# A change to a kernel

A Trainium2 kernel in raw Bass. Each change is traced through the code before it is run; then its result is given, and at the end why.

## The inputs

The reference program's inputs, by name, type and shape:

~~~text
x: float32 [6250, 256]
src: int32 [106250]
dst: int32 [106250]
L0_gnn_W_root: float32 [256, 256]
L0_gnn_W_neigh: float32 [256, 256]
L0_gnn_b: float32 [256]
L0_ffn_router_w1: float32 [256, 128]
L0_ffn_router_b1: float32 [128]
L0_ffn_router_w2: float32 [128, 6]
L0_ffn_router_b2: float32 [6]
L0_ffn_expert_w1: float32 [6, 256, 256]
L0_ffn_expert_b1: float32 [6, 256]
L0_ffn_expert_w2: float32 [6, 256, 256]
L0_ffn_expert_b2: float32 [6, 256]
L0_ffn_expert_w3: float32 [6, 256, 256]
L0_ffn_expert_b3: float32 [6, 256]
~~~

## The kernel

This version passes the check below. Parts that the changes do not touch are left out, as marked.

~~~python
from contextlib import ExitStack
import concourse.bass as bass
from concourse import mybir
F32 = mybir.dt.float32
F16 = mybir.dt.float16
I32 = mybir.dt.int32
I16 = mybir.dt.int16
U32 = mybir.dt.uint32
ALU = mybir.AluOpType
ACT = mybir.ActivationFunctionType
AX_X = mybir.AxisListType.X
P = 128
EPS = 1e-5
SQUARES = 6
HOTS = 6
BANKS = 4
LAG = 3
OFFS = 8
TOP_PAD = 8
GROUP = 4
ALL_ONE = dict(allow_small_or_imprecise_dtypes=True)
class Count:
    def __init__(self):
        self.n = 0
    def up(self, by=1):
        self.n += by
        return self.n
def gnn_moe_kernel(nc, x, src, dst, w_root, w_neigh, b_gnn, rw1, rb1, rw2, rb2,
                   ew1, eb1, ew2, eb2, ew3, eb3, out):
    N, D = x.shape
    E = src.shape[0]
    NE, _, HID = ew1.shape
    RH = rw1.shape[1]
    KD = D // P
    KH = HID // P
    NB = -(-N // P)
    LAST = N - (NB - 1) * P
    FULL, TAIL = divmod(E, P)
    T = FULL + (TAIL > 0)
    C = 8
    TC = -(-T // C)
    TW = C * TC
    R8 = 8
    RT = P // R8
    GG = -(-((TC * P + 2 * NB * (R8 - 1)) // R8) // P)
    HI = GG * R8
    NT = ((E + NB * (R8 - 1)) // R8 + NB * (RT - 1)) // RT
    NTR = -(-NT // R8) * R8
    SPARE_ROW = NTR * RT
    TJ = -(-NT // P)
    W1 = D + 2
    W2 = 2 * D
    CODE = 256
    HALF = 1024
    SLOTS = 24
    BT = 13
    MR = 14
    BY_POOL = (0, 3)
    FIRST = 12
    DIGIT = 64
    ROWS_T = TC + 2
    BY_ACT = 10
    CH = 7
    NCH = -(-NB // CH)
    HD = 3
    HR, XS = 2, 3
    YB, YG, XR = 4, 6, 4
    SPREAD = 150
    AHEAD = 6
    with ExitStack() as ctx:
        def sb(name, shape, dt=F32):
            return ctx.enter_context(nc.sbuf_tensor(name, shape, dt))
        def sem(name):
            return ctx.enter_context(nc.semaphore(name))
        def flat(a):
            return a.rearrange("p c b -> p (c b)")
        xn_table = nc.dram_tensor("xn_table", [NB * P, D], F32, kind="Internal").ap()
        h_table = nc.dram_tensor("h_table", [NB * P, D], F32, kind="Internal").ap()
        edge_list = nc.dram_tensor("edge_list", [SPARE_ROW + C * GG * P, R8], F32, kind="Internal").ap()
        block_of = nc.dram_tensor("block_of", [1, P * TJ], I32, kind="Internal").ap()
        node = sb("node", [P, NB, D])
# ... lines 82 to 95 left out
        def take(n):
            nonlocal taken
            taken += n
            assert taken <= NB * D
            return free[:, taken - n:taken]
# ... lines 101 to 112 left out
        earlier = take(TC // 2).bitcast(F16)
# ... lines 114 to 116 left out
        def take_cb(n=NB):
            return take(C * n).rearrange("p (c b) -> p c b", c=C)
        nrow, cum, row0, before, move, whole_rows = (take_cb() for _ in range(6))
# ... lines 120 to 122 left out
        hot = graph[:, 0:HOTS * P].rearrange("p (r m) -> p r m", m=P)
        idx = graph[:, HOTS * P:HOTS * P + NT].bitcast(U32)
        local = graph[:, HOTS * P + NT:HOTS * P + NT + NTR]
        offs = graph[0:1, HOTS * P + NT + NTR:HOTS * P + NT + NTR + P * TJ].bitcast(I32)
        iota = sb("iota", [P, P])
        ident = sb("ident", [P, P])
        below = sb("below", [P, P])
        ones = sb("ones", [P, P])
# ... lines 131 to 145 left out
        wg = late[:, 0:2 * KD * D].rearrange("p (k n) -> p k n", n=D)
        tmp = late[:, 2 * KD * D:4 * KD * D].rearrange("p (a n) -> p a n", a=2)
        lhs = late[:, 4 * KD * D:6 * KD * D].rearrange("p (a n) -> p a n", a=2)
        bg = late[0:1, 6 * KD * D:6 * KD * D + D]
# ... lines 150 to 155 left out
        ps = [ctx.enter_context(nc.psum_tensor(f"ps{i}", [P, 512], F32)) for i in range(8)]
        at = 0
        def carve_sort(n):
            nonlocal at
            at += n
            return big[:, at - n:at]
# ... lines 162 to 184 left out
        NG = len(groups)
        cut = [0, 4, 7, 10, NG]
        chunks = [range(groups[i][0], groups[j - 1][-1] + 1) for i, j in zip(cut, cut[1:])]
        NS = len(chunks)
        tiles_in = [(2 * P * len(c) + NE * (P - 1)) // P for c in chunks]
        tile0 = [sum(tiles_in[:s]) for s in range(NS + 1)]
        XT = tile0[-1]
        CB, CT = max(len(c) for c in chunks), max(tiles_in)
        assert CT <= P
        W12 = KD * HID + KH * HID + 2 * KH
        REC = W12 + KH * D + D
# ... lines 196 to 218 left out
        NBR = 2 * NE * KH + 1
# ... lines 220 to 246 left out
        WR = 3
# ... lines 248 to 261 left out
        y_table = [nc.dram_tensor(f"y_table{s}", [c * P, D], F32, kind="Internal").ap() for s, c in enumerate(tiles_in)]
# ... lines 263 to 314 left out
        s_one = sem("ones_set")
        s_row = [sem(f"row_in_{i}") for i in range(SLOTS)]
        s_hot = [sem(f"edge_hot_made_{i}") for i in (1, 2)]
        s_sum = [sem(f"tile_summed_{i}") for i in (1, 2)]
# ... lines 319 to 322 left out
        s_rP = sem("root_product")
        s_rA = sem("root_kept")
# ... lines 325 to 380 left out
        N_EDGE_DMA = 2 + 2 * (TAIL > 0)
        slot_i, low3, lane_i = bucket_i, other_i, bucket_f.bitcast(I32)
        def across(a, t0, n, m):
            return a[:, t0:t0 + n, :].unsqueeze(2).to_broadcast([P, n, m // 2, 2])
        def counted(n, m):
            return iota_h[:, 0:m].rearrange("p (m q) -> p m q", q=2).unsqueeze(1).to_broadcast([P, n, m // 2, 2])
        def paired(a):
            return a.rearrange("p t (m q) -> p t m q", q=2)
        def sp_edges(e):
            for t, a, n in ((src_i, src, 1), (dst_i, dst, 2)):
                e.dma_start(t[:, 0:FULL], a[0:P * FULL].rearrange("(p t) -> p t", p=P)).then_inc(s_edges, 16)
                if TAIL:
                    e.wait_ge(s_pads, n)
                    e.dma_start(t[0:TAIL, FULL:T], a[P * FULL:E].rearrange("(p t) -> p t", t=1)).then_inc(s_edges, 16)
            e.dma_start(wg[:, 0:KD, :], w_root.rearrange("(k p) n -> p k n", p=P)).then_inc(s_wg, 16)
            e.dma_start(wg[:, KD:2 * KD, :], w_neigh.rearrange("(k p) n -> p k n", p=P)).then_inc(s_wg, 16)
            e.dma_start(bg[:, :], b_gnn.rearrange("(a n) -> a n", a=1)).then_inc(s_wg, 16)
            e.wait_ge(s_const, 5)
            e.dma_start(edge_list[0:SPARE_ROW, :].rearrange("(p k) a -> p (k a)", p=P),
                        local[:, :]).then_inc(s_zeroed, 16)
            for n, (a, z) in enumerate(((0, FIRST), (FIRST, NB))):
                e.wait_ge(s_digit, 2)
                for h in range(2):
                    e.dma_start(hot_t[TC + h:TC + h + 1, a:z, :], digits[a:z, h, :]).then_inc(s_based[n], 16)
            e.wait_ge(s_xpad, 1)
            e.dma_start(node[:, 0:NB - 1, :], x[0:(NB - 1) * P, :].rearrange("(b p) d -> p b d", p=P)).then_inc(s_x, 16)
            e.dma_start(node[0:LAST, NB - 1, :], x[(NB - 1) * P:N, :]).then_inc(s_x, 16)
            e.wait_ge(s_seg, 1)
            e.dma_start(block_of.rearrange("a (p j) -> p (a j)", p=P), seg_i[:, :]).then_inc(s_offs, 16)
            e.wait_ge(s_offs, 16)
            e.dma_start(offs[:, :], block_of).then_inc(s_offs, 16)
        def pool_edges(e):
            e.iota(iota[:, :], [[1, P]], base=0, channel_multiplier=0, **ALL_ONE).then_inc(s_const, 1)
            e.iota(seg_k[:, :], [[1, TJ]], base=0, channel_multiplier=TJ, **ALL_ONE).then_inc(s_const, 1)
            e.iota(rownum[:, :], [[P, GG]], base=0, channel_multiplier=1, **ALL_ONE).then_inc(s_const, 1)
            e.memset(ones[:, :], 1.0).then_inc(s_const, 1)
            e.memset(local[:, :], 0.0).then_inc(s_const, 1)
            e.memset(ident[:, :], 0.0).then_inc(s_const, 1)
            e.iota(far[:, :], [[CODE, NT - T]], base=0, channel_multiplier=CODE * ((N - NT + T) // P),
# ... lines 420 to 429 left out
            for h, weight in ((0, float(DIGIT)), (1, 1.0)):
                e.wait_ge(s_earlier, 2 + h)
                e.affine_select(out=earlier[0:ROWS_T, :], in_=earlier[0:ROWS_T, :], compare_op=ALU.not_equal,
                                fill=weight, base=-(TC + h), pattern=[[0, TC]],
                                channel_multiplier=1).then_inc(s_earlier, 1)
            e.iota(minus, [[-1, NB]], base=0, channel_multiplier=0, **ALL_ONE).then_inc(s_minus_b, 1)
            e.wait_ge(s_bucket, 3)
            for b in range(NB):
# ... lines 438 to 458 left out
        def pe_edges(e):
# ... lines 460 to 472 left out
            e.wait_ge(s_nrow, 2)
            e.matmul(ps[4][0:NB, 0:C], below[0:NB, 0:NB], small_t[0:NB, 3, :], start=True, stop=True).then_inc(s_row0, 1)
            e.matmul(ps[5][:, 0:C * NB], ones[0:NB, :], flat(nrow_wide)[0:NB, :], start=True, stop=True).then_inc(s_row0, 1)
            e.wait_ge(s_earlier, 4)
            for b in range(NB):
# ... lines 478 to 506 left out
        def act_edges(e):
            for i in range(2):
                e.wait_ge(s_bkt_t, i + 1)
                e.activation(bucket_t[0:TC, i * 512:(i + 1) * 512], ps[i][0:TC, :], ACT.Copy).then_inc(s_bkt_c, 1)
            e.wait_ge(s_minus_b, 1)
            e.wait_ge(s_bucket, 3)
            made = 0
            for b in range(NB):
                if b % 5 not in BY_POOL:
# ... lines 516 to 520 left out
                    if b >= MR:
                        e.wait_ge(s_pick, 2 * (b - MR + 1))
                    e.activation(mask[b % MR], aside[made % 2], ACT.Relu, bias=ones[:, 0:1], scale=-1.0).then_inc(s_maska, 1)
            e.wait_ge(s_code, 1)
            for k in range(TW // BT):
# ... lines 526 to 536 left out
        def act_low(e, c):
            e.wait_ge(s_sorted, (c + 1) * TC // BT)
            if c >= 2:
                e.wait_ge(s_list, c - 1)
            e.activation(lowpart[:, c % 2, :], ps[4 + c % 2][:, HI:2 * HI], ACT.Copy).then_inc(s_lowp, 1)
        def dve_edges(e):
            e.memset(src_i[:, FULL:TW], NB * P).then_inc(s_pads, 1)
            e.memset(dst_i[:, FULL:TW], 0).then_inc(s_pads, 1)
            e.wait_ge(s_const, 1)
            e.tensor_copy(iota_h, iota[:, :]).then_inc(s_wide, 1)
            e.wait_ge(s_edges, 16 * N_EDGE_DMA)
            e.tensor_scalar(bucket_i, src_i, 7, None, ALU.logical_shift_right).then_inc(s_bucket, 1)
# ... lines 549 to 590 left out
            e.tensor_tensor(nrow_wide[0:NB, :, :], ident[0:NB, 0:NB].unsqueeze(1).to_broadcast([NB, C, NB]),
                            fill_t.unsqueeze(2).to_broadcast([NB, C, NB]), ALU.mult).then_inc(s_nrow, 1)
            e.wait_ge(s_v, v.up())
            e.tensor_scalar(need_i, need_i, 3, None, ALU.logical_shift_right).then_inc(s_v, 1)
# ... lines 595 to 604 left out
            e.tensor_tensor(base_i[0:NB, :].rearrange("p (c n) -> p c n", c=C),
                            base_t[0:NB, :].rearrange("p (c n) -> p c n", c=C),
                            off_t.unsqueeze(2).to_broadcast([NB, C, P]), ALU.add).then_inc(s_v, 1)
            e.wait_ge(s_v, v.up())
            e.tensor_scalar(digit_i[0][0:NB, :], base_i[0:NB, :], 6, None, ALU.logical_shift_right).then_inc(s_v, 1)
# ... lines 610 to 632 left out
            e.wait_ge(s_v, v.up())
            e.tensor_copy(high, bucket_i.unsqueeze(2).to_broadcast([P, TW, 2])).then_inc(s_v, 1)
            e.wait_ge(s_v, v.up())
            e.tensor_scalar(bucket_i, dst_i, 3, 8, ALU.bitwise_and, ALU.logical_shift_left).then_inc(s_v, 1)
# ... lines 637 to 646 left out
            e.wait_ge(s_v, v.n)
            e.tensor_copy(low, low_h.unsqueeze(2).to_broadcast([P, TW, 2])).then_inc(s_v, 1)
            v.up()
            for b in range(NB):
# ... lines 651 to 668 left out
            e.wait_ge(s_v, v.up())
            e.tensor_copy(lane_of, lane_i.unsqueeze(2).to_broadcast([P, TW, 2])).then_inc(s_v, 1)
            e.tensor_tensor(col_of, slot_i.unsqueeze(2).to_broadcast([P, TW, 2]),
                            low3.unsqueeze(2).to_broadcast([P, TW, 2]), ALU.add).then_inc(s_v, 1)
            e.wait_ge(s_v, v.up(2))
            e.memset(before[:, 0, :], 0.0).then_inc(s_v, 1)
# ... lines 675 to 691 left out
            e.wait_ge(s_v, v.up())
            e.tensor_tensor(move, before, start_f.unsqueeze(1).to_broadcast([P, C, NB]), ALU.add).then_inc(s_v, 1)
            e.wait_ge(s_v, v.up())
            e.tensor_tensor(move, move, row0, ALU.subtract).then_inc(s_v, 1)
# ... lines 696 to 707 left out
            e.tensor_copy(code_f, high[:, :, 0]).then_inc(s_code, 1)
            e.memset(node[:, NB - 1, :], 0.0).then_inc(s_xpad, 1)
            e.wait_ge(s_wide, 1)
            for k in range(TW // BT):
# ... lines 712 to 723 left out
                for i, part, u in ((0, high, BY_ACT), (1, low, 0)):
                    e.tensor_tensor(paired(hot_col[:, r, u:BT, i, :]), paired(is_col[:, r, u:BT, :]),
                                    across(part, k * BT + u, BT - u, HI), ALU.mult).then_inc(s_hcold, 1)
                if t == 1 and c:
                    dve_list(e, c - 1)
                if t == 3:
                    dve_rows(e, c)
            dve_list(e, C - 1)
            e.tensor_tensor(seen, end_f.unsqueeze(1).to_broadcast([P, TJ, NB]),
                            seg_k[:, :].unsqueeze(2).to_broadcast([P, TJ, NB]), ALU.is_le).then_inc(s_v, 1)
            e.wait_ge(s_v, v.up())
            e.tensor_reduce(seg[:, :], seen, AX_X, ALU.add).then_inc(s_v, 1)
            e.wait_ge(s_v, v.up())
            e.tensor_scalar(seg[:, :], seg[:, :], float(NB - 1), None, ALU.min).then_inc(s_v, 1)
            e.wait_ge(s_v, v.up())
            e.tensor_scalar(seg_i[:, :], seg[:, :], float(W2), None, ALU.mult).then_inc(s_seg, 1)
        def dve_list(e, c):
            e.wait_ge(s_lowp, c + 1)
            e.scalar_tensor_tensor(lists[:, c, :], ps[4 + c % 2][:, 0:HI], float(HALF), lowpart[:, c % 2, :],
                                   ALU.mult, ALU.add).then_inc(s_list, 1)
        def dve_rows(e, c):
            shape = [P, GG, NB + 1]
            a = passed[c % 2]
            if c == 0:
                e.wait_ge(s_const, 3)
            e.tensor_tensor(a, row_at[:, c, :].unsqueeze(1).to_broadcast(shape),
                            rownum[:, :].unsqueeze(2).to_broadcast(shape), ALU.is_le).then_inc(s_v, 1)
            e.wait_ge(s_v, v.up())
            e.tensor_tensor(a, a, jump[:, c, :].unsqueeze(1).to_broadcast(shape), ALU.mult).then_inc(s_v, 1)
            e.wait_ge(s_v, v.up())
            e.tensor_reduce(dest_f[:, c, :], a, AX_X, ALU.add).then_inc(s_v, 1)
            e.wait_ge(s_v, v.up())
            e.tensor_tensor(dest[:, c, :], dest_f[:, c, :], rownum[:, :], ALU.add).then_inc(s_dest, 1)
        def sp_nodes(e):
            e.wait_ge(s_scat, 16 * C * GG)
            e.wait_ge(s_dest, C)
            e.dma_start(loaded_tiles[:, 0:whole, :],
                        tiles_of[0:whole * P, :].rearrange("(j p) q -> p j q", p=P)).then_inc(s_lists, 16)
            if rest:
                e.dma_start(loaded_tiles[0:rest, whole, :], tiles_of[whole * P:NT, :]).then_inc(s_lists, 16)
            for i in XN_ORDER:
                b0, b1 = i * CH, min(NB, i * CH + CH)
                e.wait_ge(*xn_made(b1 - 1))
                e.dma_start(xn_table[b0 * P:b1 * P, :].rearrange("(b p) d -> p b d", p=P),
                            node[:, b0:b1, :]).then_inc(s_xnout, 16)
        BY_SCALE = (1, 4)
        XN_ORDER = (0, 1, 2, 3, 4, 5, 6)
        assert NCH == len(XN_ORDER)
        def xn_made(b):
            if b // CH in BY_SCALE:
                return s_xna, sum(1 for a in range(b + 1) if a // CH in BY_SCALE)
            return s_xn, sum(1 for a in range(b + 1) if a // CH not in BY_SCALE)
        def act_nodes(e):
            e.wait_ge(s_var, 1)
            e.activation(nsc[:, 1, :], nsc[:, 0, :], ACT.Sqrt).then_inc(s_root, 1)
            e.wait_ge(s_minus, 1)
            for b in range(NB):
                if b // CH in BY_SCALE:
                    e.activation(node[:, b, :], node[:, b, :], ACT.Identity, bias=nsc[:, 2, b:b + 1],
                                 scale=rstd[:, b:b + 1]).then_inc(s_xna, 1)
        def dve_rsqrt(e, b0, n):
            var, root, quot = (nsc[:, i, b0:b0 + n] for i in range(3))
            e.reciprocal(quot, root).then_inc(s_v, 1)
            e.wait_ge(s_v, v.up())
            e.tensor_tensor(quot, quot, var, ALU.mult).then_inc(s_v, 1)
            e.wait_ge(s_v, v.up())
            e.tensor_tensor(root, root, quot, ALU.add).then_inc(s_v, 1)
            e.wait_ge(s_v, v.up())
            e.tensor_scalar(root, root, 0.5, None, ALU.mult).then_inc(s_v, 1)
            e.wait_ge(s_v, v.up())
            e.reciprocal(rstd[:, b0:b0 + n], root).then_inc(s_v, 1)
            e.wait_ge(s_v, v.up())
        def dve_nodes(e):
            e.wait_ge(s_x, 32)
            for b in range(NB):
                e.bn_stats(stats[:, b, :], node[:, b, :]).then_inc(s_v, 1)
            e.wait_ge(s_v, v.up(NB))
            for b in range(NB):
# ... lines 802 to 807 left out
            for b in range(NB):
                if b // CH not in BY_SCALE:
                    e.tensor_scalar(node[:, b, :], node[:, b, :], mv[:, b, 0:1], rstd[:, b:b + 1], ALU.subtract,
                                    ALU.mult).then_inc(s_xn, 1)
            e.wait_ge(s_listT, 1)
            e.wait_ge(s_sorted, TW // BT)
            for i in range(-(-TJ // per)):
                a, z = i * 512, min(NT, (i + 1) * 512)
                e.tensor_copy(ci[:, a:z], ps[i][:, 0:z - a]).then_inc(s_v, 1)
                v.up()
# ... lines 818 to 827 left out
            e.wait_ge(s_v, v.up())
            e.tensor_scalar(local[:, 0:NT], cl, -1.0, None, ALU.add).then_inc(s_v, 1)
            e.wait_ge(s_idx, 1)
            e.wait_ge(s_v, v.up())
# ... lines 832 to 836 left out
        STRIDE = NT // (NB + 2)
        def beside(k):
            return k // STRIDE if k % STRIDE == 0 and k // STRIDE <= NB else None
        def rows_in(k, i):
            if i == 0:
                return 16 * (k // SLOTS + 1)
            ring = SLOTS - SQUARES
            return 16 * (len(range(k % ring, NT, SLOTS)) + k // ring + 1)
        def pool_pass(e, i):
            table, ring = ((xn_table, SLOTS), (h_table, SLOTS - SQUARES))[i]
            if i == 0:
                e.wait_ge(s_idx, 1)
                e.wait_ge(s_xnout, 16 * NCH)
                e.wait_ge(s_one, 1)
            else:
                e.wait_ge(s_hout, 16 * NCH)
                e.wait_ge(s_mP, NB)
            for k in range(NT):
                slot = k % ring
                if k >= ring:
                    e.wait_ge(s_sum[i], k - ring + 1)
                row = rows2[:, slot, :] if i else rows1[:, slot, 0:D]
                e.indirect_dma_start(out=row, out_offset=None, in_=table,
                                     in_offset=bass.IndirectOffsetOnAxis(ap=idx[:, k:k + 1], axis=0)
                                     ).then_inc(s_row[slot], 16)
                if i and k == AHEAD:
                    e.wait_ge(s_mclr, NB)
                    e.iota(lane_no, [[0, 1]], base=0, channel_multiplier=1, **ALL_ONE).then_inc(s_pad, 1)
                    e.memset(logits, -1e30).then_inc(s_pad, 1)
        def act_pass(e, i):
            for k in range(NT):
                if i:
                    ring = SLOTS - SQUARES
                    slot, sq = k % ring, ring + k % SQUARES
                    e.wait_ge(s_row[slot], rows_in(k, 1))
                    if k >= SQUARES:
                        e.wait_ge(s_sum[1], k - SQUARES + 1)
                    e.activation(rows2[:, sq, :], rows2[:, slot, :], ACT.Square).then_inc(s_sq, 1)
                    if k == SPREAD:
                        act_spread(e)
                elif beside(k) is not None:
                    act_root(e, beside(k))
        def pe_pass(e, i):
            ring, width = ((SLOTS, W1), (SLOTS - SQUARES, W2))[i]
            for k in range(NT):
                slot, sq = k % ring, ring + k % SQUARES
                moving, out_ = rows1[:, slot, :], ps[k % BANKS][:, 0:width]
                e.wait_ge(s_row[slot], rows_in(k, i))
                e.wait_ge(s_hot[i], k + 1)
                if i:
                    moving = rows2[:, slot:sq + 1:sq - slot, :]
                    out_ = out_.rearrange("p (a w) -> p a w", a=2)
                    e.wait_ge(s_sq, k + 1)
                if k >= BANKS:
                    e.wait_ge(s_add[i], k - BANKS + 1)
                e.matmul(out_, hot[:, k % HOTS, :], moving, start=True, stop=True).then_inc(s_sum[i], 1)
                if i and k == SPREAD:
                    pe_spread(e)
                if i == 0 and beside(k) is not None:
                    pe_root(e, beside(k))
        def dve_places(a):
            z = min(NT, a + OFFS)
            _, places = nc.values_load_multi_w_load_instructions(
                offs[0:1, a:z], engines=[mybir.EngineType.DVE], min_val=0, max_val=(NB - 1) * W2,
                skip_runtime_bounds_check_because="the block's number was limited to NB - 1")
            return dict(zip(range(a, z), places))
        def dve_pass(e, i):
            width = (W1, W2)[i]
            if i:
                e.wait_ge(s_h, NB)
                e.wait_ge(s_mclr, NB)
            else:
                e.wait_ge(s_offs, 32)
            place = dve_places(0)
            for k in range(NT + LAG):
                a = k - LAG
                if a >= 0 and a % OFFS == 0 and a + OFFS < NT:
                    place.update(dve_places(a + OFFS))
                if k < NT:
                    if k >= HOTS:
                        e.wait_ge(s_sum[i], k - HOTS + 1)
                    e.tensor_scalar(hot[:, k % HOTS, :], iota[:, :], local[:, k:k + 1], None,
                                    ALU.is_equal).then_inc(s_hot[i], 1)
                if a >= 0:
                    e.wait_ge(s_sum[i], a + 1)
                    if a:
                        e.wait_ge(s_add[i], a)
                    block = acc[:, bass.ds(place.pop(a), width)]
                    e.tensor_tensor(block, ps[a % BANKS][:, 0:width], block, ALU.add).then_inc(s_add[i], 1)
        def pe_root(e, b):
            if b < NB:
                e.wait_ge(*xn_made(b))
                if b >= 2:
                    e.wait_ge(s_rL, b - 1)
                for j in range(KD):
                    m = e.transpose(ps[4 + b % 2][:, j * P:(j + 1) * P], node[:, b, j * P:(j + 1) * P], ident[:, :])
                m.then_inc(s_rT, 1)
            if b:
                a = b - 1
                e.wait_ge(s_rL, a + 1)
                if a == 0:
                    e.wait_ge(s_wg, 48)
                if a >= 2:
                    e.wait_ge(s_rA, a - 1)
                for j in range(KD):
                    e.matmul(ps[6 + a % 2][:, 0:D], lhs[:, a % 2, j * P:(j + 1) * P], wg[:, j, :], start=(j == 0),
                             stop=False)
                e.matmul(ps[6 + a % 2][:, 0:D], ones[0:1, :], bg[:, :], start=False, stop=True).then_inc(s_rP, 1)
        def act_root(e, b):
            if b < NB:
                e.wait_ge(s_rT, b + 1)
                if b >= 2:
                    e.wait_ge(s_rP, b - 1)
                e.activation(lhs[:, b % 2, 0:D], ps[4 + b % 2][:, 0:D], ACT.Copy).then_inc(s_rL, 1)
            if b:
                a = b - 1
                e.wait_ge(s_rP, a + 1)
                if a == 0:
                    e.wait_ge(s_xnout, 16 * NCH)
                e.activation(node[:, a, :], ps[6 + a % 2][:, 0:D], ACT.Copy).then_inc(s_rA, 1)
        def dve_h(e):
            e.wait_ge(s_add[0], NT)
            e.tensor_copy(deg[:, :], by_block[:, :, D]).then_inc(s_deg, 1)
            e.wait_ge(s_deg, 1)
            e.tensor_scalar(rden[:, :], deg[:, :], 1.0, None, ALU.max).then_inc(s_v, 1)
            e.wait_ge(s_v, v.up())
            e.reciprocal(rden[:, :], rden[:, :]).then_inc(s_v, 1)
            e.tensor_scalar(deg[:, :], deg[:, :], -0.5, None, ALU.mult).then_inc(s_deg, 1)
            e.wait_ge(s_v, v.up())
            for b in range(-1, NB):
                if b + 1 < NB:
                    a = b + 1
                    if a >= HD:
                        e.wait_ge(s_mT, a - HD + 1)
                    e.tensor_scalar(mean[:, a % HD, :], by_block[:, a, 0:D], rden[:, a:a + 1], None,
                                    ALU.mult).then_inc(s_mean, 1)
                if b >= 1:
                    dve_pre(e, b - 1)
            dve_pre(e, NB - 1)
        def dve_pre(e, b):
            e.wait_ge(s_mP, b + 1)
            if b == 0:
                e.wait_ge(s_rA, NB)
            if b >= HD:
                e.wait_ge(s_h, b - HD + 1)
            e.tensor_tensor(pre[:, b % HD, :], ps[HD + b % HD][:, 0:D], node[:, b, :], ALU.add).then_inc(s_pre, 1)
        def pool_h(e):
            e.wait_ge(s_deg, 2)
            for b in range(NB):
                e.memset(by_block[:, b, D:W2], 0.0)
                e.wait_ge(s_h, b + 1)
                e.tensor_scalar(by_block[:, b, 0:D], node[:, b, :], deg[:, b:b + 1], None, ALU.mult).then_inc(s_mclr, 1)
        def pe_h(e):
            for b in range(NB + 1):
                if b < NB:
                    e.wait_ge(s_mean, b + 1)
                    if b >= HD:
                        e.wait_ge(s_mL, b - HD + 1)
                    elif b == 0:
                        e.wait_ge(s_add[0], NT)
                    for j in range(KD):
                        m = e.transpose(ps[b % HD][:, j * P:(j + 1) * P], mean[:, b % HD, j * P:(j + 1) * P],
                                        ident[:, :])
                    m.then_inc(s_mT, 1)
                if b:
                    a = b - 1
                    e.wait_ge(s_mL, a + 1)
                    if a >= HD:
                        e.wait_ge(s_pre, a - HD + 1)
                    for j in range(KD):
                        m = e.matmul(ps[HD + a % HD][:, 0:D], left[:, a % HD, j * P:(j + 1) * P], wg[:, KD + j, :],
                                     start=(j == 0), stop=(j == KD - 1))
                    m.then_inc(s_mP, 1)
        def act_h(e):
            for b in range(NB + 1):
                if b < NB:
                    e.wait_ge(s_mT, b + 1)
                    if b >= HD:
                        e.wait_ge(s_mP, b - HD + 1)
                    e.activation(left[:, b % HD, :], ps[b % HD][:, 0:D], ACT.Copy).then_inc(s_mL, 1)
                if b:
                    a = b - 1
                    e.wait_ge(s_pre, a + 1)
                    e.activation(node[:, a, :], pre[:, a % HD, :], ACT.Relu).then_inc(s_h, 1)
        def sp_h(e):
            for i in range(NCH):
                b0, b1 = i * CH, min(NB, i * CH + CH)
                e.wait_ge(s_h, b1)
                e.dma_start(h_table[b0 * P:b1 * P, :].rearrange("(b p) d -> p b d", p=P),
                            node[:, b0:b1, :]).then_inc(s_hout, 16)
        SORT = ((0,), (1,), (2,), (3, "sums"), (4,), (5,), (6,), (7,), (8,), (9, "places"), (10,), (11, "places"), (12,))
        SORT_SLOWLY = ((0,), (1, 2), (3,), ("sums",), (4,), (5,), (6,), (7,), (8,), (9,), ("places",), (10,), (11,),
                       ("places", 12))
        plan, span_of, span_no = [], {}, {}
        def half_of(g):
            return range(-(-len(groups[g]) // 2))
        def pair_of(g, h):
            return groups[g][2 * h:2 * h + 2]
        def side_work():
            ticks = {}
            def put(t, *stage):
                ticks.setdefault(t, []).append(stage)
            def x1_of(pair, t):
                for j, g in enumerate(pair):
                    put(t + j, "x1", g)
                    for h in half_of(g):
                        put(t + j, "tanh", g, h)
                    put(t + 3 + j, "x2", g)
                return t + 3 + len(pair)
# ... lines 1046 to 1058 left out
            def x1_slowly(pair, t):
                for g in pair:
                    put(t, "x1", g)
                    for h in half_of(g):
                        t += 1
                        put(t, "tanh", g, h)
                    put(t + 2, "x2", g)
                return t + 3
# ... lines 1067 to 1081 left out
            def sort_of(s, t, ticks_of):
                halves = iter(range(2))
                for i, steps in enumerate(ticks_of):
                    for step in steps:
                        if step == "sums":
                            put(t + i, "sums", s)
                        elif step == "places":
                            put(t + i, "places", s, next(halves))
                        else:
                            put(t + i, "sort", s, step)
                return t + len(ticks_of)
            pairs = [[list(range(g, min(g + 2, z))) for g in range(a, z, 2)] for a, z in zip(cut, cut[1:])]
            for i, pair in enumerate(pairs[0]):
                x1_of(pair, 2 * i)
# ... lines 1096 to 1108 left out
        def plan_last_stages():
# ... lines 1110 to 1120 left out
            for k in range(XT):
# ... lines 1122 to 1135 left out
                if s:
                    space = (tiles_in[s] - 4) / len(chunks[s - 1])
                    for i, b in enumerate(chunks[s - 1]):
                        if k - tile0[s] == 4 + int(i * space):
                            plan.append(("bring", b))
                        if k - tile0[s] == min(4 + int(i * space) + 2, tiles_in[s] - 1):
                            plan.append(("back", b))
            for i, b in enumerate(chunks[-1]):
# ... lines 1144 to 1149 left out
        N_EW = 16 * (1 + 3 * NE)
        y_pairs = [list(range(k, min(k + 2, z))) for a, z in zip(tile0, tile0[1:]) for k in range(a, z, 2)]
        pair_no = {k: q for q, pair in enumerate(y_pairs) for k in pair}
        def y_written(q):
            return s_yout[q % (YB // 2)], 16 * (q // (YB // 2) + 1)
        def sp_records(e):
# ... lines 1156 to 1166 left out
            for i in range(NE):
                for at_, a in ((0, ew1), (KD * HID, ew2), (W12, ew3)):
                    e.dma_start(records[:, i, at_:at_ + KH * D].rearrange("p (k n) -> p k n", k=KH),
                                a[i].rearrange("(k p) n -> p k n", p=P)).then_inc(s_ew, 16)
# ... lines 1171 to 1173 left out
        def sp_h_again(e, g):
            b0, n = groups[g][0], len(groups[g])
            if g >= HR:
                e.wait_ge(s_u, g - HR + 1)
            e.dma_start(h_again[:, g % HR, 0:n, :],
                        h_table[b0 * P:(b0 + n) * P, :].rearrange("(b p) d -> p b d", p=P)).then_inc(s_hin[g % HR], 16)
        def sp_x_again(e, g):
            b0, n = groups[g][0], len(groups[g])
            e.wait_ge(s_vv, g + 1)
            if g >= XS:
                e.wait_ge(s_x1, g - XS + 1)
            if g < NG - 1:
                e.dma_start(xn[:, b0:b0 + n, :],
                            x[b0 * P:(b0 + n) * P, :].rearrange("(b p) d -> p b d", p=P)).then_inc(s_xin[g % XS], 16)
            else:
                e.wait_ge(s_vv, NG + 1)
                e.dma_start(xn[0:LAST, b0, :], x[b0 * P:N, :]).then_inc(s_xin[g % XS], 16)
        def sp_last(e):
            for stage, n, *step in plan:
                if stage == "x1":
                    sp_x_again(e, n)
                    if n + HR < NG:
                        sp_h_again(e, n + HR)
                elif stage == "flip" and step[0] == half_of(n)[-1]:
                    b0, m = groups[n][0], len(groups[n])
                    e.wait_ge(s_xn2, b0 + m)
# ... lines 1200 to 1209 left out
        def sp_store(e, b):
            b0 = groups[b // GROUP][0]
            full = b + 1 if b < NB - 1 else b
            e.wait_ge(s_acc, 2 * (b + 1))
            if full > b0:
                e.dma_start(out[b0 * P:full * P, :].rearrange("(b p) d -> p b d", p=P),
                            x1[:, b0:full, :]).then_inc(s_out, 16)
            if b == NB - 1:
                e.dma_start(out[b * P:N, :], x1[0:LAST, b, :]).then_inc(s_out, 16)
        def sp_end(e):
            e.wait_ge(s_out, 16 * (sum(1 for g in groups if min(g[-1] + 1, NB - 1) > g[0]) + 1))
            e.wait_ge(s_hout, 16 * NCH)
            e.wait_ge(s_xnout, 16 * NCH)
            e.wait_ge(s_offs, 32)
            e.wait_ge(s_zeroed, 16)
            e.wait_ge(s_scat, 16 * C * GG)
            for i in range(2):
                e.wait_ge(s_xnout2[i], 16 * len(range(i, NG, 2)))
            for q in range(len(y_pairs) - YB // 2, len(y_pairs)):
                e.wait_ge(*y_written(q))
        def pool_last(e):
            for stage, n, *step in plan:
                if stage == "fetch":
                    pool_fetch(e, n)
                elif stage == "bring":
                    pool_bring(e, n)
        def pool_fetch(e, k):
            s = chunk_of[k]
            last = chunks[s][-1] // GROUP
            e.wait_ge(s_srt, s + 1)
            for g in (last - 1, last):
                e.wait_ge(s_xnout2[g % 2], 16 * (g // 2 + 1))
            if k >= XR:
                e.wait_ge(s_turn, k - XR + 1)
            e.indirect_dma_start(out=xg[:, k % XR, :], out_offset=None, in_=xn_table,
                                 in_offset=bass.IndirectOffsetOnAxis(ap=tok[:, k:k + 1], axis=0)
                                 ).then_inc(s_xg[k % XR], 16)
        def pool_bring(e, b):
            s = [b in c for c in chunks].index(True)
            for c in range(2):
                i = 2 * b + c
                for q in range(pair_no[tile0[s + 1] - 1] - YB // 2 + 1, pair_no[tile0[s + 1] - 1] + 1):
                    e.wait_ge(*y_written(q))
                if i >= YG:
                    e.wait_ge(s_acc, i - YG + 1)
                e.indirect_dma_start(out=y_in[:, i % YG, :], out_offset=None, in_=y_table[s],
                                     in_offset=bass.IndirectOffsetOnAxis(ap=y_row[:, c, b:b + 1], axis=0)
                                     ).then_inc(s_back[i % YG], 16)
# ... lines 1258 to 1297 left out
        def dve_variation(e, g):
            b0, n = groups[g][0], len(groups[g])
            s_part, q_part = (by_block[:, b0:b0 + n, i * D:(i + 1) * D] for i in range(2))
            e.wait_ge(s_hin[g % HR], 16 * (g // HR + 1))
            e.tensor_tensor(s_part, s_part, h_again[:, g % HR, 0:n, :], ALU.mult).then_inc(s_u, 1)
            e.wait_ge(s_u, g + 1)
            e.scalar_tensor_tensor(s_part, s_part, -2.0, q_part, ALU.mult, ALU.add).then_inc(s_vv, 1)
            if g == NG - 1:
                e.wait_ge(s_vv, NG)
                e.memset(q_part, 0.0).then_inc(s_vv, 1)
        def dve_x1(e, g):
            b0, n = groups[g][0], len(groups[g])
            e.wait_ge(s_tanh, b0 + n)
            e.wait_ge(s_xin[g % XS], 16 * (g // XS + 1))
            e.tensor_tensor(x1[:, b0:b0 + n, :], x1[:, b0:b0 + n, :], xn[:, b0:b0 + n, :], ALU.add).then_inc(s_x1, 1)
            e.wait_ge(s_x1, g + 1)
            for b in groups[g]:
                e.bn_stats(stats[:, b, :], x1[:, b, :]).then_inc(s_stat, 1)
        def dve_route(e, g, step):
# ... lines 1317 to 1329 left out
            if step == 5:
# ... lines 1331 to 1335 left out
                e.tensor_tensor(logits[:, b0:b0 + n, 0:NE],
                                ps[6][:, 0:n * TOP_PAD].rearrange("p (i m) -> p i m", m=TOP_PAD)[:, :, 0:NE],
                                wide_b2.unsqueeze(1).to_broadcast([P, n, NE]), ALU.add).then_inc(s_lga, 1)
        def dve_sort(e, s, step):
            blocks, nt = chunks[s], tiles_in[s]
# ... lines 1341 to 1366 left out
            elif step == 2:
                e.wait_ge(s_v, v.n)
                e.tensor_tensor(pk, lg, top[:, 0:n, 0:1].to_broadcast(shape), ALU.subtract).then_inc(s_so, 1)
                e.tensor_tensor(s_d, top[:, 0:n, 1], top[:, 0:n, 0], ALU.subtract).then_inc(s_so, 1)
            elif step == 3:
# ... lines 1372 to 1419 left out
            elif step == 6:
                e.tensor_tensor(plc, cum_, tot, ALU.subtract).then_inc(s_v, 1)
                e.wait_ge(s_v, v.up())
                e.tensor_tensor(plc, plc, off.unsqueeze(2).to_broadcast(by_expert), ALU.add).then_inc(s_v, 1)
                e.wait_ge(s_v, v.up())
                e.tensor_tensor(place[:, 0:NE * n], place[:, 0:NE * n], ps[7][:, 0:NE * n], ALU.add).then_inc(s_v, 1)
# ... lines 1426 to 1452 left out
            elif step in (8, 10):
# ... lines 1454 to 1456 left out
                e.tensor_tensor(th[:, 1, :, :], iota[:, 0:nt].unsqueeze(1).to_broadcast(wide),
                                tile_f[:, c, 0:n].unsqueeze(2).to_broadcast(wide), ALU.is_equal).then_inc(s_v, 1)
                e.wait_ge(s_v, v.up())
                if s == 0 and c == 0:
# ... lines 1461 to 1477 left out
        def act_last(e):
            for stage, n, *step in plan:
# ... lines 1480 to 1488 left out
                elif stage == "flip":
# ... lines 1490 to 1494 left out
                    e.activation(xnT[n % 2][:, j:j + m, :, :].rearrange("p b k m -> p (b k m)"), ps[4][:, 0:m * D],
                                 ACT.Copy).then_inc(s_xnM, 1)
                elif stage == "route":
                    act_route(e, n, step[0])
# ... lines 1499 to 1508 left out
                elif stage == "turn":
                    e.wait_ge(s_turn, n + 1)
                    if n >= 2:
                        e.wait_ge(s_l1, n - 1)
                    e.activation(xT[:, n % 2, :], ps[0][:, 0:D], ACT.Copy).then_inc(s_moved, 1)
                elif stage == "layer1":
                    e.wait_ge(s_l1, n + 1)
# ... lines 1516 to 1532 left out
        def act_spread(e):
            e.wait_ge(s_bT, 1)
            e.activation(bias_cols, ps[5][:, 0:NBR], ACT.Copy).then_inc(s_b3a, 1)
            e.wait_ge(s_b3a, 1)
            for i in range(2):
                e.activation(records[:, :, W12 - 2 * KH + i * KH:W12 - KH + i * KH],
                             bias_cols[:, i * NE * KH:(i + 1) * NE * KH].rearrange("p (e k) -> p e k", e=NE),
                             ACT.Copy).then_inc(s_b3a, 1)
            e.wait_ge(s_b3, 1)
            e.activation(wide_b2, ps[4][:, 0:NE], ACT.Copy).then_inc(s_b3a, 1)
            for i in range(NE):
                e.wait_ge(s_b3, i + 2)
                e.activation(records[:, i, W12 + KH * D:REC], ps[6 + i % 2][:, 0:D], ACT.Copy).then_inc(s_b3a, 1)
        def act_route(e, g, step):
            blocks = groups[g]
            n = len(blocks)
            if step == 0 and g in span_of:
                b0, m = span_of[g]
                e.wait_ge(s_ag, span_no[g] + 1)
                e.activation(nsc[:, 1, b0:b0 + m], nsc[:, 0, b0:b0 + m], ACT.Sqrt).then_inc(s_sq2, 1)
            elif step == 3:
                e.wait_ge(s_rh, g + 1)
                if g:
                    e.wait_ge(s_lg, g)
                e.activation(rh[:, 0:n * P], ps[5][:, 0:n * P], ACT.Relu, bias=br1).then_inc(s_rha, 1)
        def pe_last(e):
            e.wait_ge(s_add[1], NT)
            for stage, n, *step in plan:
# ... lines 1561 to 1581 left out
                elif stage == "layer2":
                    e.wait_ge(s_h1, n + 1)
                    if n:
                        e.wait_ge(s_h2, n)
                    pe_layer(e, n, ps[2], KD * HID, h1[:, n % 2, :]).then_inc(s_l2, 1)
                elif stage == "layer3":
                    e.wait_ge(s_rec, chunk_of[n] + 1)
# ... lines 1589 to 1599 left out
        def pe_spread(e):
            e.wait_ge(s_rw, 96)
            e.transpose(ps[5][:, 0:NBR], bias_rows, ident[0:NBR, 0:NBR]).then_inc(s_bT, 1)
            e.matmul(ps[4][:, 0:NE], ones[0:1, :], row_b2, start=True, stop=True).then_inc(s_b3, 1)
            e.wait_ge(s_ew, N_EW)
            for i in range(NE):
                if i >= 2:
                    e.wait_ge(s_b3a, 4 + i - 1)
                e.matmul(ps[6 + i % 2][:, 0:D], ones[0:1, :], row_b3[:, i * D:(i + 1) * D], start=True,
                         stop=True).then_inc(s_b3, 1)
        def pe_layer(e, k, bank, left_at, moving):
            for m in range(KH):
                for j in range(KD):
                    at_ = left_at + j * HID + m * P
                    t = e.matmul(bank[:, m * P:(m + 1) * P], wbuf[:, k % WR, at_:at_ + P], moving[:, j * P:(j + 1) * P],
                                 start=(j == 0), stop=(j == KD - 1))
            return t
        def pe_flip(e, g, h):
            if (g, h) == (0, 0):
                e.wait_ge(s_b3a, 4 + NE)
            else:
                e.wait_ge(s_xnM, moves[g] + h)
            for i, b in enumerate(pair_of(g, h)):
                e.wait_ge(s_xn2, b + 1)
                for k in range(KD):
                    at_ = (i * KD + k) * P
                    m = e.transpose(ps[4][:, at_:at_ + P], xn[:, b, k * P:(k + 1) * P], ident[:, :])
            m.then_inc(s_xnT, 1)
# ... lines 1628 to 1645 left out
        def pe_sums(e, s):
            n = len(chunks[s])
            e.wait_ge(s_som, s + 1)
            if s:
                e.wait_ge(s_srt, s)
            e.matmul(ps[7][:, 0:NE * n], below[:, :], member[:, 0:NE * n], start=True, stop=True)
            e.matmul(ps[7][:, 256:256 + NE * n], ones[:, :], member[:, 0:NE * n], start=True,
                     stop=True).then_inc(s_sob, 1)
        def pe_places(e, s, c):
            n, nt = len(chunks[s]), tiles_in[s]
            th = tile_hot[:, 0:2 * n * nt].rearrange("p (a b j) -> p a b j", a=2, b=n)
            e.wait_ge(s_lhot, 2 * s + c + 1)
            for i in range(n):
                m = e.matmul(ps[7][:, 0:2 * nt].rearrange("p (a j) -> p a j", a=2), lane_hot[:, i, :],
                             th[:, :, i, :], start=(c == 0 and i == 0), stop=(c == 1 and i == n - 1))
            m.then_inc(s_tokp, 1)
        block = ctx.enter_context(nc.Block())
        @block.sync
        def _(e):
            sp_edges(e)
            sp_nodes(e)
            sp_h(e)
            sp_records(e)
            sp_last(e)
            sp_end(e)
        @block.tensor
        def _(e):
            pe_edges(e)
            pe_pass(e, 0)
            pe_h(e)
            pe_pass(e, 1)
            pe_last(e)
        @block.vector
        def _(e):
            dve_edges(e)
            dve_nodes(e)
            dve_pass(e, 0)
            dve_h(e)
            dve_pass(e, 1)
            dve_last(e)
        @block.scalar
        def _(e):
            act_edges(e)
            act_nodes(e)
            act_pass(e, 0)
            act_h(e)
            act_pass(e, 1)
            act_last(e)
        @block.gpsimd
        def _(e):
            pool_edges(e)
            pool_pass(e, 0)
            pool_h(e)
            pool_pass(e, 1)
            pool_last(e)
_INS = ["x", "src", "dst", "L0_gnn_W_root", "L0_gnn_W_neigh", "L0_gnn_b", "L0_ffn_router_w1", "L0_ffn_router_b1",
        "L0_ffn_router_w2", "L0_ffn_router_b2", "L0_ffn_expert_w1", "L0_ffn_expert_b1", "L0_ffn_expert_w2",
        "L0_ffn_expert_b2", "L0_ffn_expert_w3", "L0_ffn_expert_b3"]
def kernel(**inputs):
# ... lines 1705 to 1709 left out
    for name in _INS:
        a = np.ascontiguousarray(inputs[name])
        arrays[f"in_{name}"] = a
        args.append(nc.dram_tensor(f"in_{name}", a.shape, mybir.dt.from_np(a.dtype), kind="ExternalInput").ap())
    args.append(nc.dram_tensor("result", arrays["in_x"].shape, F32, kind="ExternalOutput").ap())
# ... lines 1715 to 1718 left out
~~~

## The check

Each version is built for the chip and then run in the instruction-level simulator with its race detector on. The run must end, and the outputs must be finite and agree with the reference within bounds. A version can fail by a data race, a semaphore race, a deadlock, NaN or inf, wrong values, a read of memory that it has not written, or a refusal by the build. The simulator fills memory that was never written with NaN and refuses most reads of bytes that still belong to an earlier tile. The race detector takes semaphore waits and drains, with what follows from them, as order. Queue order serves between TensorE's matmuls and transposes, except in the row-tile case below; on another engine it does not order a compute instruction's write after an earlier compute instruction's read, whatever the distance. It also counts as data races, when nothing orders them, two engines on one PSUM bank and 32-partition quadrant, reads included; two matmuls from different row tiles of one tiling mode into one bank and quadrant; and two Pool instructions in which different Q7 cores both read or both write the same 16 partitions, the cores being counted from each operand's start partition. A wait on an engine's compute instruction covers its earlier compute instructions. Most reads of SBUF or PSUM bytes last written under another tensor's name are refused, padding included.

## Change 1, to the kernel above

~~~diff
--- before.py
+++ after.py
@@ -882,13 +882,17 @@
                 slot, sq = k % ring, ring + k % SQUARES
                 moving, out_ = rows1[:, slot, :], ps[k % BANKS][:, 0:width]
                 e.wait_ge(s_row[slot], rows_in(k, i))
-                e.wait_ge(s_hot[i], k + 1)
+                if k % 2 == 0:
+                    e.wait_ge(s_hot[i], k // 2 + 1)
                 if i:
                     moving = rows2[:, slot:sq + 1:sq - slot, :]
                     out_ = out_.rearrange("p (a w) -> p a w", a=2)
                     e.wait_ge(s_sq, k + 1)
                 if k >= BANKS:
                     e.wait_ge(s_add[i], k - BANKS + 1)
+                if i == 0:
+                    e.matmul(ps[7][:, D:W2], hot[:, k % HOTS, :], ones[:, :].unsqueeze(1).to_broadcast([P, KD, P]),
+                             start=True, stop=True)
                 e.matmul(out_, hot[:, k % HOTS, :], moving, start=True, stop=True).then_inc(s_sum[i], 1)
                 if i and k == SPREAD:
                     pe_spread(e)
@@ -912,10 +916,12 @@
                 a = k - LAG
                 if a >= 0 and a % OFFS == 0 and a + OFFS < NT:
                     place.update(dve_places(a + OFFS))
-                if k < NT:
+                if k < NT and k % 2 == 0:
+                    n = min(2, NT - k)
                     if k >= HOTS:
-                        e.wait_ge(s_sum[i], k - HOTS + 1)
-                    e.tensor_scalar(hot[:, k % HOTS, :], iota[:, :], local[:, k:k + 1], None,
+                        e.wait_ge(s_sum[i], k + n - HOTS)
+                    e.tensor_tensor(hot[:, k % HOTS:k % HOTS + n, :], iota[:, :].unsqueeze(1).to_broadcast([P, n, P]),
+                                    local[:, k:k + n].unsqueeze(2).to_broadcast([P, n, P]),
                                     ALU.is_equal).then_inc(s_hot[i], 1)
                 if a >= 0:
                     e.wait_ge(s_sum[i], a + 1)
~~~

### Trace

**Step 1. Hunks in order.**
- pe_pass, wait: `e.wait_ge(s_hot[i], k + 1)` becomes a wait on even k only, for `k // 2 + 1`. It touches s_hot and the reads of `hot`.
- pe_pass, new matmul: in pass 0 each trip first writes `ps[7][:, D:W2]`. The stationary operand is `hot[:, k % HOTS, :]`, the moving one is `ones` broadcast to [P, KD, P]. It carries no increment.
- dve_pass: one `tensor_tensor` is_equal on even k fills `n = min(2, NT - k)` slots of `hot` and increments s_hot[i] once. The wait becomes `s_sum[i] >= k + n - HOTS`.

**Step 2. Count of s_hot.** DVE increments once for k = 0, 2, 4 and so on.
- PE trip 0 waits for 1 and trip 2 waits for 2.
- Trip 1 has no wait, but PE passed the wait for 1 at trip 0, and that instruction wrote slots 0 and 1.
- Trip 150 waits for 76, and the increment at k = 150 is the 76th.
- If NT is odd, the last even k is NT-1 with n = 1, and its own wait covers it.

The increments come from one engine, in order, so each value has one meaning. This closes.

**Step 3. Reuse of hot slots.** HOTS = 6, so even k gives first slots 0, 2 and 4. The slice `k % HOTS:k % HOTS + n` ends at 6 at most.
- At k = 6 the write covers slots 0 and 1, last read by trips 0 and 1. The wait is 6+2-6 = 2, so both main matmuls are complete.
- At k = 150 slots 0 and 1 were read by trips 144 and 145. The wait is 146, which is trip 145's increment.
- With n = 1 the wait is k-5, which releases the one slot.

Is the new matmul's read of `hot` covered as well? It is issued just before the matmul that increments s_sum. The Trainium skill's TensorE page says matmuls start and complete in program order, so that increment covers it.

Pass 1 starts with no s_sum wait for k < 6, but dve_h already waited `s_add[0] >= NT`, which follows all pass 0 matmuls. This closes.

**Step 4. Deadlock by the stricter wait.** DVE at even k waits for s_sum = k-4, that is, trip k-5 done. That trip needs `s_add >= (k-5) - 4 + 1 = k-8`. DVE has by then issued the adds up to a = k-4, giving k-3. The hot tile of trip k-5 was made at or before k-5.

In the tail, k runs to NT+2, and adds a = NT-3 to NT-1 need only tiles already made. No cycle appears.

**Step 5. Operands of the new tensor_tensor.** The output is [P, n, P]. `iota` is broadcast on the middle axis and `local[:, k:k + n]` on the last, so all shapes agree. The inputs are fp32 SBUF tensors that start at partition 0, hence one quadrant. Column k+n-1 is at most NT-1, inside `local`'s NTR columns, of which `local[:, 0:NT]` fills the first NT. Lines 832 to 836, after that write, are left out. Element [p, j, m] is iota[m] == local[p, k+j], the former value.

**Step 6. Operands of the new matmul.** `rows2[:, slot:sq + 1:sq - slot, :]` has two rows of D columns, and its output is `ps[..][:, 0:W2]`; a bank holds 512 fp32, so 2D ≤ 512. The new output has D columns, D to 2D-1, inside ps[7]. The moving operand has KD*P = D elements per partition, with a zero step.

The output is written as two dimensions and the moving operand as three. Elsewhere the printed code rearranges to equal shapes. The Trainium skill does not say whether the builder insists on that, and no printed line decides it. `ones` was set by Pool in pool_edges and already feeds PE there.

**Step 7. Who else uses ps[7] during pass 0?** pe_root writes `ps[6 + a % 2][:, 0:D]`, so odd a uses ps[7]. ACT reads it with `e.activation(node[:, a, :], ps[6 + a % 2][:, 0:D], ACT.Copy).then_inc(s_rA, 1)`.

First, the accumulation. The new matmul has start=True and clears the bank's written bits, also for columns 0:D. The root group (KD products and the bias) is issued whole inside one pe_root call, so no new matmul falls inside it. The clear alters bits and not data, so the finished sum survives. Values are safe on this count.

**Step 8. Is ACT's read ordered with the next new matmul?** The columns differ, but bank and quadrants are the same. NCH = 7 with CH = 7 puts NB at 43 to 49. `if k == SPREAD` must occur for the later stages, so NT > 150 and STRIDE is at least 2.

At k = 2*STRIDE, pe_root(2) runs with a = 1. Its matmuls fill `ps[7][:, 0:D]`, and the last raises s_rP to 2. ACT's act_root(2) waits `s_rP >= 2` and then reads ps[7].

PE goes straight on to k = 2*STRIDE + 1. Its waits are:
- s_row[slot], raised by Pool's indirect DMA;
- s_hot[0] if k is even, raised by DVE;
- `s_add[0] >= k - 3`, raised by DVE.

None is raised by ACT. Do they imply s_rA indirectly? Pool in pass 0 waits on s_sum per trip. DVE waits on s_sum, s_add and s_offs; its `s_rA` wait stands in dve_pre, after pass 0. So no path leads from the read for a = 1 to this matmul.

**Step 9. Later waits on s_rA.** pe_root has `if a >= 2: e.wait_ge(s_rA, a - 1)`. For a = 3 at k = 4*STRIDE it asks for 2, which covers the read for a = 1. By then the new matmul has written ps[7] on trips 2*STRIDE+1 onward, at least one of them before even the a = 2 call. The same happens for a = 3, 5 and so on.

Before the change ps[7] was written in pass 0 only behind that wait. The PSUM page of the Trainium skill says that two engines on one bank and quadrant collide even at disjoint columns, so the column split gives no cover.

**Step 10. After pass 0.** Columns D:W2 of ps[7] are read by no printed line before being rewritten. pe_sums and pe_places start their groups afresh. The earlier edge-phase users of ps[7] are partly left out and stay undecided.

**Step 11. Forecast.** The paired hot tiles hold in count, slot reuse and value. The shape difference in step 6 is an open build question with no deciding line. The unordered pair in step 8 exists on every schedule: PE writes ps[7][:, D:W2] while ACT's read of ps[7][:, 0:D] has no wait between them. A PSUM bank race is expected first.

Verdict before the run: it fails with a data race (chance of passing: 5 in 100).

### Result

The version failed with a data race.

~~~text
PsumBankConflict: PSUM bank conflict (core 0): Activation READ(ps7) and the earlier PE WRITE(ps7) both use PSUM bank 7, partitions 0-31, and nothing orders them: the earlier instruction is PE instruction #1428 and engine Activation is only synchronized with PE instructions through #1421.
Prior Instruction I-2213 :  PE Matmult wait:S[tile_added_1]>=35 out=[dt.float32@ps7_set+256:[[512, 128], [1, 256]]] in=[dt.float32@ones_set:[[128, 128], [0, 2], [1, 128]], dt.float32@graph_set+256:[[3422, 128], [1, 128]]] start_tensor_calc=True stop_tensor_calc=True tile_size=(128, 128) tile_position=(0, 0) 
Current Instruction I-39174 : ACT Activation wait:S[root_product]>=2 out=[dt.float32@node_set+256:[[12544, 128], [1, 256]]] in=[dt.float32@ps7_set:[[512, 128], [1, 256]], 0, 1, 0] func=ActivationFunctionType.Copy  update:S[root_kept]++1
~~~

## Trying a fix

Step 8 found this. ACT's read after `root_product>=2` is `act_root(2)` reading ps7 for a = 1. PE #1428 is the added matmul of trip 38, whose `tile_added_1>=35` is k - 3. ACT's wait reaches only #1421. The output needs a bank that ACT leaves alone.

~~~diff
--- before.py
+++ after.py
@@ -892,5 +892,5 @@
                     e.wait_ge(s_add[i], k - BANKS + 1)
                 if i == 0:
-                    e.matmul(ps[7][:, D:W2], hot[:, k % HOTS, :], ones[:, :].unsqueeze(1).to_broadcast([P, KD, P]),
+                    e.matmul(ps[k % BANKS][:, 0:D], hot[:, k % HOTS, :], ones[:, :].unsqueeze(1).to_broadcast([P, KD, P]),
                              start=True, stop=True)
                 e.matmul(out_, hot[:, k % HOTS, :], moving, start=True, stop=True).then_inc(s_sum[i], 1)
~~~

The added matmul now shares the bank of its trip's main matmul. It stands behind the same `s_hot` and `s_add` waits, so DVE's last read of that bank is over. The main matmul then overwrites columns 0:D with start=True, in queue order, and `s_sum` covers both. ps[7] returns to its former users. Paired hot tiles stay as traced. The remaining risk is a second fault in left-out lines that the first one hid. Chance of passing: 92 in 100.

The patched version passed the check.

The run confirms that the conflict is gone, and it reported no other in the patched version. It was not run on a chip. The patch cures the fault: the added matmul stays, behind the waits it already had, and the patch adds no wait. No printed line reads its product, so the main matmul may overwrite it. The added matmul and the paired hot tiles passed together, and neither was tested alone.

## Why change 1 failed

The deciding rule is the check's: two engines on one PSUM bank and 32-partition quadrant need an order, reads included. The Trainium skill's PSUM page agrees and measured errors and wrong reads at disjoint columns, so a chip would be harmed when the accesses overlap (not run). Before the change only `pe_root` wrote `ps[7]` in pass 0, and its `s_rA` wait for `a - 1` covered ACT's read at `a - 2`.

The trace in hindsight. Step 8 decided it. Step 7 rightly found that the clear leaves the finished sum's data alone.

One statement is false. Step 9: "Before the change ps[7] was written in pass 0 only behind that wait". The wait stands under `if a >= 2`, so the write at `a` = 1 had no `s_rA` wait; those at `a` = 3, 5 and on had it. The finding is unaffected.

The build accepted the moving operand, printed as `[0, 2], [1, 128]`, against an output of `[1, 256]`, which settles step 6's open question. Step 10 left the edge-phase users of `ps[7]` open on left-out lines. The patched version takes the added matmul off that bank, so its pass does not settle that point.

To carry over. When an added matmul writes spare columns of a PSUM bank, list every other engine's access to that bank and quadrant, in this phase and in any other that may run beside it, and find the wait or chain of waits that orders each against every trip's write; disjoint columns do not separate them.
